# A change to a kernel

A Trainium2 kernel in raw Bass. Each change is traced through the code before it is run; then its result is given, and at the end why.

## The inputs

From the reference program:

~~~python
kernel_name = 'mk_conv_preact_d2_conv_nchw256_r2_8e9379'
~~~

The reference program's inputs, by name, type and shape:

~~~text
x: float32 [16, 128, 32, 32]
L0_conv_router_w: float32 [8, 256]
L0_conv_fused_w: float32 [1024, 16, 3, 3]
L0_conv_shared_w: float32 [128, 16, 1, 1]
L0_conv_gn_shared_g: float32 [128]
L0_conv_gn_shared_b: float32 [128]
L0_conv_expert_g: float32 [8, 128]
L0_conv_expert_b: float32 [8, 128]
L1_conv_qkv_w: float32 [384, 128]
L1_conv_qkv_b: float32 [384]
L1_conv_proj_w: float32 [128, 128]
L1_conv_proj_b: float32 [128]
L1_conv_cpb_w1: float32 [128, 2]
L1_conv_cpb_b1: float32 [128]
L1_conv_cpb_w2: float32 [8, 128]
L1_conv_dw_w: float32 [128, 1, 7, 7]
~~~

## The kernel

This version passes the check below. Parts that the changes do not touch are left out, as marked.

~~~python
from contextlib import ExitStack
import concourse.bass as bass
from concourse import mybir
F32 = mybir.dt.float32
F16 = mybir.dt.float16
BF16 = mybir.dt.bfloat16
I32 = mybir.dt.int32
U32 = mybir.dt.uint32
ALU = mybir.AluOpType
ACT = mybir.ActivationFunctionType
AX = mybir.AxisListType
B, C, H, W = 16, 128, 32, 32
PIX = H * W
HALF = PIX // 2
E = 8
TOP = 2
QD = 32
Q = C // QD
HEADS, HD = 8, 16
WS = 8
TOK = WS * WS
ROWS = H // WS
WROW = PIX // ROWS
PAIRS = (PIX // TOK) // 2
PAD = 3
HP = H + 2 * PAD
DWK = 7
TAP_RING = 3
HANK = 64
# ... lines 30 to 33 left out
GC = C // E
SH = 2 * 3 * GC
WPAD = W + 2
RUN = H * WPAD + W
WQ, WK, WV, WP, WSH = (C * n for n in range(5))
# ... lines 39 to 44 left out
SHG, SHB, BQ, BK, BV, BP = range(VEC, VEC + 6)
# ... lines 46 to 50 left out
TABLE = WS * REL * WS
TCOLS = TBL + TABLE
G_CONV, G_QKV, G_IMAGE = 6, 8, 14
SM_SETUP, SM_IMAGE = 4, PAIRS + 2
P_QK = 2
P_Y = 3
P_SILU = 5
P_X = 5
SEMS = """
w_loaded x_loaded0 x_loaded1 x_loaded2 x_loaded3
setup_dve setup_act setup_pe setup_pool setup_root
xin_loaded xn_saved rows_loaded xn_done chosen chosen_w g_ready
y_copied bn_done aggr_done squares_done sums_done sm_ready setup_read group_read group_square group_var
rstd_done coef_scale coef_shift coefs_done silu_done sum_shared sum_first xr_done
# ... lines 65 to 71 stand in the diff
        def sb(name, shape, dt=F32):
            return ctx.enter_context(nc.sbuf_tensor(name, shape, dt))
        def bank(name):
            return ctx.enter_context(nc.psum_tensor(name, [C, 512], F32))
        vt = sb("vt", [C, QD * SLOT])
        vt16 = vt[:, :].bitcast(F16).rearrange("p (i b c y) -> p i b c y", i=2, b=B, c=QD)
        pe_t = vt[:, :].rearrange("p (i b c y) -> p i b c y", i=2, b=B, c=QD)[:, :, :, :, 0:H // 2]
        vst = sb("vst", [C, 2, QD, HP], F16)
        xall = vt[:, 0:B * PIX].rearrange("p (b n) -> p b n", b=B)
# ... lines 81 to 87 stand in the diff
        xw = sb("xw", [C, PIX])
        vn = sb("vn", [C, PIX])
        vtmp = sb("vtmp", [C, PIX])
        o = sb("o", [C, PIX])
        qhl = sb("qhl", [C, 2, PIX], F16)
        khl = sb("khl", [C, 2, PIX], F16)
        kpar = sb("kpar", [C, 2, 2 * PAIRS, 2, TOK], F16)
        stack = sb("stack", [C, 3 * Q * PIX // 2])
        qs = stack[:, 0:Q * PIX // 2].bitcast(F16).rearrange("p (i n) -> p i n", i=Q)
# ... lines 97 to 102 left out
        wsel = sb("wsel", [SH, TOP, 2 * C])
        w = sb("w", [C, WCOLS])
        cc = sb("cc", [C, CCOLS])
        bias = sb("bias", [C, Q * C], F16)
# ... lines 107 to 110 left out
        gn0 = sb("gn0", [C, 2, B])
        route = sb("route", [C, B, 4])
        rnum = sb("rnum", [1, B * 4], I32)
# ... lines 114 to 134 left out
        rs = sb("rs", [B, 64])
        rb = sb("rb", [B, B, 4])
# ... lines 137 to 143 stand in the diff
        for t in (kpar[:, :, :, :, :].rearrange("p t w a m -> p (t w a m)").bitcast(F32),
                  vp[:, :, :, :].rearrange("p w i c -> p (w i c)")):
            free += [t[:, 0:PIX], t[:, PIX:2 * PIX]]
        acc = free[0:B]
        evac = [stack[:, n * PIX:(n + 1) * PIX] for n in range(2)]
# ... lines 149 to 154 left out
        xs = nc.dram_tensor("xs", [C, (H + 2) * WPAD], F32).ap()
        sq_d = nc.dram_tensor("sq_d", [2, C, PIX], F16).ap()
        sk_d = nc.dram_tensor("sk_d", [2, C, 2 * PIX], F16).ap()
        acc_d = nc.dram_tensor("acc_d", [B, C, PIX], F32).ap()
        sem = {n: ctx.enter_context(nc.semaphore(n)) for n in SEMS}
        tap_loaded = [sem[f"tap_loaded{n}"] for n in range(TAP_RING)]
# ... lines 161 to 194 stand in the diff
            xb = x.rearrange("b c h w -> c b (h w)")
            sp.dma_start(w[:, :], wa).then_inc(sem["w_loaded"], 16)
            sp.dma_start(cc[:, :], cst).then_inc(sem["w_loaded"], 16)
            sp.dma_start(tc[:, 0:TCOLS], tmp).then_inc(sem["w_loaded"], 16)
            sp.dma_start(l1s[:, :], l1).then_inc(sem["w_loaded"], 16)
            for n in range(4):
# ... lines 201 to 224 stand in the diff
                                 sq_d[t, :, n:n + HALF].rearrange("(i c) n -> c i n", i=Q)).then_inc(stacked[half], 16)
                for part, t in enumerate((0, 0, 1)):
# ... lines 227 to 250 stand in the diff
                if c == 0:
                    sp.wait_ge(sem["tap_zero"], 1)
                if c >= TAP_RING:
                    sp.wait_ge(sem["tap_lo"], c - TAP_RING + 1)
                for m in range(2):
                    src = bass.AP(dw.tensor, (QD * m + c) * 2 * DWK * HANK, [[1, QD], [HANK, 2 * DWK], [1, QD]])
                    dst = taps[QD * m:QD * m + QD, c % TAP_RING, :].rearrange("p (r x) -> p r x", x=2 * QD)
# ... lines 258 to 264 stand in the diff
                load_x1(b)
                if has1:
                    save_qk(b + 1)
                    stack_qk(b + 1, 0)
                if has2:
                    save_xr(b + 2)
                if has1:
                    stack_qk(b + 1, 1)
                else:
                    for c in range(TAP_RING):
                        load_taps(c)
                save_acc(b)
            save_xr(0)
            save_qk(0)
# ... lines 279 to 285 stand in the diff
                if b % 2:
                    sp.wait_ge(sem["pool_added"], b // 2 + 1)
                else:
                    sp.wait_ge(sem["out_done"], b + 2)
                sp.dma_start(out[b].rearrange("c h w -> c (h w)"), acc[b]).then_inc(sem["stored"], 16)
            sp.wait_ge(sem["stored"], 16 * B)
        @block.gpsimd
        def _(pool):
            pool.memset(power[:, :], -0.5)
            pool.memset(xn[:, :, :], 0.0)
            pool.memset(ct[:, :], 0.0)
            pool.memset(vst[:, :, :, :], 0.0)
            pool.memset(vp[:, :, :, :], 0.0).then_inc(sem["setup_pool"], 1)
# ... lines 299 to 334 stand in the diff
                        pool.dma_start(dst, src).then_inc(sem["rows_loaded"], 16)
            def rsqrt(j, n, count):
                pool.wait_ge(sem["group_var"], 2 * j + n + 1)
# ... lines 338 to 375 stand in the diff
            for n in range(B // 2):
                pool.wait_ge(sem["evac_done"], 2 * n + 2)
                nc.gpsimd.tensor_tensor(acc[2 * n + 1], acc[2 * n + 1], evac[n % 2],
                                        ALU.add).then_inc(sem["pool_added"], 1)
        @block.scalar
        def _(act):
            act.wait_ge(sem["setup_pe"], 1)
            act.activation(hb[:, 0:TABLE // 2], tbk[0][:, 0:TABLE // 2], ACT.Silu, scale=BN)
            act.activation(hb[:, TABLE // 2:], sbk[0][:, 0:TABLE // 2], ACT.Silu, scale=BN).then_inc(sem["setup_act"], 1)
            act.wait_ge(sem["setup_pe"], 2)
            act.activation(xw[:, 0:512], tbk[1][:, :], ACT.Sigmoid, scale=BN).then_inc(sem["setup_act"], 1)
            act.wait_ge(sem["setup_dve"], 8)
            act.activation(srs[:, B:2 * B], ssq[:, :], ACT.Sqrt).then_inc(sem["setup_act"], 1)
            for n in range(2):
                act.wait_ge(sem["setup_dve"], (14, 19)[n])
                act.activation(rs[:, 8:16], rs[:, 0:8], ACT.Exp, bias=rs[:, 16:17],
# ... lines 392 to 414 stand in the diff
                for h in range(2):
                    act.wait_ge(sem["g_ready"], u + 2 * k + h + 1)
                    act.activation(y[:, k, h * HALF:(h + 1) * HALF], g[h][:, :],
                                   ACT.Identity).then_inc(sem["y_copied"], 1)
            def silu(j, k):
                act.wait_ge(sem["coefs_done"], j + 1)
                act.activation(y[:, k, :], y[:, k, :], ACT.Silu, bias=coef[:, 1, k:k + 1],
# ... lines 422 to 428 stand in the diff
                src = xr[:, :].rearrange("p (wy r wx c) -> p wy r wx c", wy=ROWS, r=WS, wx=ROWS)
                dst = xw[:, :].rearrange("p (wy wx r c) -> p wy r wx c", wy=ROWS, r=WS, wx=ROWS)
                for wy in range(ROWS):
                    last = act.activation(dst[:, wy], src[:, wy], ACT.Identity, bias=coef2[:, 1:2],
                                          scale=coef2[:, 0:1])
                last.then_inc(sem["xw_done"], 1)
            def high_qk(b, n):
                dst, col, used, each, hi = ((qhl, BQ, "q_saved", 16, "q_hi"), (khl, BK, "k_split", 1, "k_hi"))[n]
                act.wait_ge(sem[used], each * b)
                for h in range(2):
                    act.wait_ge(sem["g_ready"], qkv_use(b) + 2 * n + h + 1)
                    act.activation(dst[:, 0, h * HALF:(h + 1) * HALF], g[h][:, :], ACT.Identity,
                                   bias=w[:, col:col + 1]).then_inc(sem[hi], 1)
            def v_out(b):
                u = qkv_use(b)
                act.wait_ge(sem["v_turned"], b)
                for h in range(2):
                    act.wait_ge(sem["g_ready"], u + 4 + h + 1)
                    act.activation(vn[:, h * HALF:(h + 1) * HALF], g[h][:, :], ACT.Identity,
                                   bias=w[:, BV:BV + 1]).then_inc(sem["v_done"], 1)
                act.wait_ge(sem["pv_done"], PAIRS * b)
                for h in range(2):
                    act.wait_ge(sem["g_ready"], u + 6 + h + 1)
                    for par in range(2):
                        rows = slice(TOK * par, TOK * par + TOK)
                        act.activation(vp[rows, PAIRS * h:PAIRS * (h + 1), :, HD * par:HD * par + HD],
                                       g[h][rows, :].rearrange("p (w i c) -> p w i c", w=PAIRS, i=Q),
                                       ACT.Identity).then_inc(sem["vp_done"], 1)
            def exponential(b, p):
                s = PAIRS * b + p
                act.wait_ge(sem["st_ready"], s + 1)
                act.wait_ge(sem["pv_done"], PAIRS * b + max(p - 1, 0))
                act.activation(pt[:, p % 2].rearrange("p w i n -> p (w i n)"), tbk[p % 2][:, :],
                               ACT.Exp).then_inc(sem["exp_done"], 1)
            def step(b, has1, has2, has3):
                if has2:
                    copy_y(b + 2, 0)
                for p in range(PAIRS):
                    if has2 and p == P_SILU:
                        silu(b + 2, 0)
# ... lines 469 to 476 stand in the diff
                    if has1 and p == 0:
# ... lines 478 to 501 stand in the diff
                               ACT.Identity).then_inc(sem["dw_copied"], 1)
            for c in range(QD):
                if c == 1:
                    act.wait_ge(sem["acc_saved"], 16 * B)
                if c % 2:
                    act.dma_start(acc[c // 2], acc_d[c // 2]).then_inc(sem["acc_loaded"], 16)
                act.wait_ge(tap_loaded[c % TAP_RING], 32 * (c // TAP_RING + 1))
                if c >= TAP_RING:
                    act.wait_ge(sem["dw_ready"], c - TAP_RING + 1)
                act.activation(taps16[0:C // 2, c % TAP_RING, 0, :], taps[0:C // 2, c % TAP_RING, :],
                               ACT.Identity).then_inc(sem["tap_hi"], 1)
# ... lines 513 to 515 left out
            for n in range(B // 2):
                if n >= 2:
                    act.wait_ge(sem["pool_added"], n - 1)
                for h in range(2):
                    act.wait_ge(sem["g_ready"], LAST_USE + 2 * (2 * n + 1) + h + 1)
                    act.activation(evac[n % 2][:, h * HALF:(h + 1) * HALF], g[h][:, :],
                                   ACT.Identity).then_inc(sem["evac_done"], 1)
        @block.vector
        def _(dve):
# ... lines 525 to 533 left out
            for b in range(B):
                dve.wait_ge(x_loaded[b // 4], 16)
                v.bn_stats(sst[:, 2 * b, :], xall[:, b, 0:HALF])
                last = v.bn_stats(sst[:, 2 * b + 1, :], xall[:, b, HALF:PIX])
            link(last)
            for b in range(B):
                last = v.bn_aggr(smv[:, b, :], sst[:, 2 * b:2 * b + 2, :].rearrange("p a s -> p (a s)"))
# ... lines 541 to 553 left out
            root, part = srs[:, B:2 * B], srs[:, 2 * B:3 * B]
# ... lines 555 to 597 left out
            src = xw[:, 0:512].rearrange("p (m h) -> p h m", h=HEADS)
            dst = bias[:, :].rearrange("p (h m) -> p h m", h=HEADS)
# ... lines 600 to 606 left out
            def group_sums(j, n, count):
# ... lines 608 to 610 left out
                v.tensor_tensor(mv[:, 0:count, 1], mv[:, 0:count, 1], sq[:, 0:count],
                                ALU.add).then_inc(sem["sums_done"], 1)
            def group_variance(j, n, count, use):
                dve.wait_ge(sem["sm_ready"], use)
                v.tensor_copy(gs[:, 0:count, :].rearrange("p k t -> p (k t)"),
                              sm[:, 0:2 * count]).then_inc(sem["group_read"], 1)
                dve.wait_ge(sem["group_read"], 2 * j + n + 1)
# ... lines 618 to 620 left out
                v.scalar_tensor_tensor(out=var[:, 0:count], in0=gs[:, 0:count, 1], scalar=EPS,
                                       in1=sq[:, 0:count], op0=ALU.add,
                                       op1=ALU.subtract).then_inc(sem["group_var"], 1)
            def y_stats(j, k):
                for h in range(2):
                    dve.wait_ge(sem["y_copied"], 6 * j + 2 * k + h + 1)
                    last = v.bn_stats(st[:, 2 * k + h, :], y[:, k, h * HALF:(h + 1) * HALF])
# ... lines 628 to 634 stand in the diff
                    dve.wait_ge(sem["aggr_done"], 2 * j + 1)
                    group_sums(j, 0, 3)
# ... lines 637 to 643 stand in the diff
                v.tensor_tensor(shift[:, :], gs[:, :, 0], coef[:, 0, :], ALU.mult).then_inc(sem["coef_shift"], 1)
# ... lines 645 to 658 stand in the diff
                    dve.wait_ge(sem["sum_shared"], j + 1)
                    v.scalar_tensor_tensor(out=xr[:, :], in0=y[:, 1, :], scalar=wk[0], in1=xr[:, :],
                                           op0=ALU.mult, op1=ALU.add).then_inc(sem["sum_first"], 1)
# ... lines 662 to 664 left out
                v.scalar_tensor_tensor(out=xr[:, :], in0=y[:, 2, :], scalar=wk[1], in1=xr[:, :],
                                       op0=ALU.mult, op1=ALU.add).then_inc(sem["xr_done"], 1)
                dve.wait_ge(sem["xr_done"], j + 1)
                for h in range(2):
# ... lines 669 to 675 stand in the diff
            def x_coefs(j):
                dve.wait_ge(sem["rstd_done"], 2 * j + 2)
# ... lines 678 to 680 left out
            def maxima(b, p):
                s = PAIRS * b + p
# ... lines 683 to 689 left out
            def outputs(b, r):
                n = ROWS * b + r
# ... lines 692 to 698 stand in the diff
                                rec[:, :].rearrange("p (x r c) -> p x r c", r=WS, x=ROWS),
                                ALU.mult).then_inc(sem["o_done"], 1)
            def low_qk(b, n):
                dst, col, hi, lo = ((qhl, BQ, "q_hi", "q_lo"), (khl, BK, "k_hi", "k_lo"))[n]
                for h in range(2):
                    part = slice(h * HALF, (h + 1) * HALF)
                    dve.wait_ge(sem[hi], 2 * b + h + 1)
                    v.scalar_tensor_tensor(out=dst[:, 1, part], in0=g[h][:, :], scalar=w[:, col:col + 1],
                                           in1=dst[:, 0, part], op0=ALU.add, op1=ALU.subtract
                                           ).then_inc(sem[lo], 1)
            def part_k(b):
                dve.wait_ge(sem["k_lo"], 2 * b + 2)
                dve.wait_ge(sem["k_saved"], 16 * b)
                for t in range(2):
                    for par in range(2):
                        last = v.tensor_scalar(kpar[:, t, :, par, :], khl[:, t, :].rearrange("p (w m) -> p w m", m=TOK),
                                               cc[:, PM + par:PM + par + 1], None, ALU.mult)
                last.then_inc(sem["k_split"], 1)
            def turn_v(b):
                dve.wait_ge(sem["v_done"], 2 * b + 2)
                dve.wait_ge(sem["vt_done"], b)
                v.transpose(vtmp[:, :].rearrange("p (c y) -> p y c", c=QD),
                            vn[:, :].rearrange("p (y x) -> p y x", x=W)[:, :, ::-1]).then_inc(sem["v_turned"], 1)
            def step(b, has1, has2, has3):
                for p in range(PAIRS):
                    s = PAIRS * b + p
                    if has2 and p == P_Y + 1:
                        group_variance(b + 2, 0, 3, sm_use(b, "gn_y"))
                    dve.wait_ge(sem["sm_ready"], sm_use(b, f"max{p}"))
                    dve.wait_ge(sem["st_ready"], s)
                    v.tensor_copy(ct[0:2 * HEADS, :], smb[0:2 * HEADS, 0:C]).then_inc(sem["ct_done"], 1)
                    if p < PAIRS - 1:
                        maxima(b, p + 1)
                    if p % 2 == 0 and p:
                        outputs(b, p // 2 - 1)
                    if has2 and p == TOP + 1:
                        y_stats(b + 2, TOP)
                    if has1 and p in (P_QK, P_QK + 1):
                        low_qk(b + 1, p - P_QK)
                    if has2 and p == P_Y + 1:
                        y_coefs(b + 2)
                    if has2 and p < TOP:
                        y_stats(b + 2, p)
                    if has1 and p == P_QK + 2:
                        part_k(b + 1)
                    if has2 and p in range(P_X, P_X + 3):
                        residual(b + 2, p - P_X)
                outputs(b, ROWS - 1)
                if has1:
                    maxima(b + 1, 0)
                    turn_v(b + 1)
                if has2:
                    group_variance(b + 2, 1, 1, sm_use(b, "gn_x"))
                for h in range(2):
                    dve.wait_ge(sem["proj_ready"], 2 * b + h + 1)
                    dve.wait_ge(sem["x1_loaded"], 16 * b + 16)
                    part = slice(h * HALF, (h + 1) * HALF)
                    v.scalar_tensor_tensor(out=x1[:, part], in0=tbk[h][:, :], scalar=btot[:, 0:1], in1=x1[:, part],
                                           op0=ALU.add, op1=ALU.add).then_inc(sem["acc_done"], 1)
                if has2:
                    x_coefs(b + 2)
# ... lines 760 to 777 left out
            residual(1, 0)
            residual(1, 1)
# ... lines 780 to 786 stand in the diff
                v.tensor_tensor(taps16[0:C // 2, r, 1, :], taps[0:C // 2, r, :], taps16[0:C // 2, r, 0, :],
                                ALU.subtract).then_inc(sem["tap_lo"], 1)
                dve.wait_ge(sem["tap_lo"], c + 1)
                v.tensor_copy(taps16[C // 2:C, r, :, :].rearrange("p t n -> p (t n)"),
                              taps16[0:C // 2, r, :, :].rearrange("p t n -> p (t n)")).then_inc(sem["tap_ready"], 1)
            def turn_back(b):
                dve.wait_ge(sem["dw_copied"], QD)
                if b >= 2:
                    dve.wait_ge(sem["g_ready"], LAST_USE + 2 * (b - 1))
                dst = (vn, vtmp)[b % 2][:, :].rearrange("p (i y x) -> p i y x", i=2, x=W)
                for half in range(2):
                    last = v.transpose(dst[:, half], pe_t[:, half, b].rearrange("p c y -> p y c"))
                last.then_inc(sem["pe_turned"], 1)
            turn_back(0)
            dve.wait_ge(sem["acc_loaded"], 16 * B)
            for b in range(B):
                if b + 1 < B:
                    turn_back(b + 1)
                for h in range(2) if b % 2 == 0 else ():
                    dve.wait_ge(sem["g_ready"], LAST_USE + 2 * b + h + 1)
                    part = slice(h * HALF, (h + 1) * HALF)
                    v.tensor_tensor(acc[b][:, part], g[h][:, :], acc[b][:, part], ALU.add).then_inc(sem["out_done"], 1)
        @block.tensor
        def _(pe):
            mm = nc.tensor.matmul
            pe.wait_ge(sem["w_loaded"], 64)
            for n, bk in enumerate((tbk[0], sbk[0])):
                at = TBL + n * TABLE // 2
                last = mm(bk[:, 0:TABLE // 2], l1s[:, :], tc[0:3, at:at + TABLE // 2], start=True, stop=True)
            last.then_inc(sem["setup_pe"], 1)
            pe.wait_ge(sem["setup_act"], 1)
            for m in range(TOK):
                at = (WS - 1 - m % WS) * REL * WS + (WS - 1 - m // WS) * WS
                for part in range(2):
                    last = mm(tbk[1][TOK * part:TOK * part + TOK, HEADS * m:HEADS * m + HEADS],
                              hb[:, at:at + TOK], w[:, CW2:CW2 + HEADS], start=True, stop=True)
            last.then_inc(sem["setup_pe"], 1)
# ... lines 824 to 827 left out
            mm(sm[0:B, 0:E], smv[:, :, 0], w[:, RWM:RWM + E], start=True, stop=False)
            mm(sm[0:B, 0:E], smv[:, :, 1], w[:, RWS:RWS + E], start=False, stop=True).then_inc(sem["sm_ready"], 1)
            pe.wait_ge(sem["setup_dve"], 28)
            mm(sm[:, 0:4 * B], tc[0:B, ONE:ONE + C], rb[:, :, :].rearrange("p b t -> p (b t)"), start=True,
               stop=True).then_inc(sem["sm_ready"], 1)
            pe.wait_ge(sem["setup_read"], 3)
# ... lines 834 to 846 stand in the diff
                        mm(g[h][:, :], w[:, WSH:WSH + C], xn[:, 1 + 16 * h:17 + 16 * h, 1:W + 1], start=True,
                           stop=True).then_inc(sem["g_ready"], 1)
                    return
                if k == 1:
                    pe.wait_ge(sem["rows_loaded"], 32 * TOP * (j + 1))
                    pe.wait_ge(sem["chosen_w"], 16 * TOP * (j + 1))
                for h in range(2):
                    pe.wait_ge(sem["y_copied"], 6 * j + 2 * (k - 1) + h + 1)
                    for dy in range(2):
                        last = mm(g[h][:, :], wsel[:, k - 1, C * dy:C * dy + C],
                                  xsh[:, k - 1, dy + 16 * h:dy + 16 * h + 16, 0:W], start=(dy == 0), stop=(dy == 1))
# ... lines 858 to 864 stand in the diff
                   start=True, stop=True).then_inc(sem["sm_ready"], 1)
# ... lines 866 to 874 stand in the diff
                for h in range(2):
                    if n:
                        pe.wait_ge(sem["q_lo"], 2 * b + h + 1)
                    mm(g[h][:, :], w[:, (WQ, WK)[n]:(WQ, WK)[n] + C], xw[:, h * HALF:(h + 1) * HALF], start=True,
                       stop=True).then_inc(sem["g_ready"], 1)
            def project_v(b):
                nat = xw[:, :].rearrange("p (wy wx r c) -> p wy r wx c", wy=ROWS, r=WS, wx=ROWS)
                for h in range(2):
                    pe.wait_ge(sem["k_lo"], 2 * b + h + 1)
                    for k in range(2):
                        last = mm(g[h][:, k * WROW:(k + 1) * WROW], w[:, WV:WV + C], nat[:, 2 * h + k],
                                  start=True, stop=True)
                    last.then_inc(sem["g_ready"], 1)
            def project_vt(b):
                wv = w[:, WV:WV + C].rearrange("p (i t c) -> p t i c", i=Q, t=2)
                for h in range(2):
                    pe.wait_ge(sem["v_done"], 2 * b + h + 1)
                    for n in range(PAIRS):
                        win = PAIRS * h + n
                        for par in range(2):
                            last = mm(g[h][TOK * par:TOK * par + TOK, n * TOK:n * TOK + TOK],
                                      xw[:, win * TOK:win * TOK + TOK], wv[:, par], start=True, stop=True)
                    last.then_inc(sem["g_ready"], 1)
            def scores(b, p):
# ... lines 899 to 903 left out
                pe.wait_ge(sem["s_max"], PAIRS * b + max(p - 1, 0))
                bk = sbk[p % 2]
                mm(bk[:, :], ident2[:, :], bias[:, :], start=True, stop=False, skip_group_check=True)
                for i in range(Q):
                    for n in range(2):
                        at = (2 * p + n) * TOK
                        last = mm(bk[TOK * n:TOK * n + TOK, C * i:C * i + C], qs[0:3 * QD, i, at:at + TOK],
                                  ks[0:3 * QD, i, 2 * at:2 * at + C], start=False, stop=(i == Q - 1), skip_group_check=True)
# ... lines 912 to 918 stand in the diff
                    mm(bk[:, i], bias[:, C * i:C * i + C], ident2[:, :], start=(i == 0), stop=False,
                       skip_group_check=True)
                for i in range(Q):
                    for n in range(2):
                        at = (2 * p + n) * TOK
                        mm(bk[:, i, n], ks[0:3 * QD, i, 2 * at:2 * at + C], qs[0:3 * QD, i, at:at + TOK],
                           start=False, stop=False, skip_group_check=True)
            def less_maxima(b, p):
# ... lines 927 to 929 left out
                for i in range(Q):
                    last = mm(bk[:, i], sel[:, C * i:C * i + C], ct[:, :], start=False, stop=(i == Q - 1),
                              skip_group_check=True)
                last.then_inc(sem["st_ready"], 1)
            def values(b, p):
# ... lines 935 to 941 left out
                for n in range(2):
                    for i in range(Q):
                        mm(pvb[QD * i:QD * i + QD, at + n * TOK:at + n * TOK + TOK], vp[:, 2 * p + n, i, :],
                           pt[:, p % 2, n, i, :], start=True, stop=True)
                for i in range(Q):
                    last = mm(pvb[QD * i:QD * i + QD, WROW + at:WROW + at + 2 * TOK], cc[:, OM:OM + QD],
                              pt[:, p % 2, :, i, :], start=True, stop=True)
                last.then_inc(sem["pv_done"], 1)
# ... lines 950 to 956 stand in the diff
                if has2:
                    convolve(b + 2, 0)
                for p in range(PAIRS):
                    if p + 1 < PAIRS:
                        scores(b, p + 1)
                    if has2 and p == P_Y + 1:
                        average(b + 2, 0, 3, AV16, PAIRS * b + p)
                    turn_maxima(b, p, has2)
                    turned_scores(b, p)
                    if p:
                        values(b, p - 1)
                    less_maxima(b, p)
                    if has2 and p < TOP:
                        convolve(b + 2, p + 1)
                    if has1 and p in (P_QK, P_QK + 1):
                        project_qk(b + 1, p - P_QK)
                if has1:
                    project_v(b + 1)
                    scores(b + 1, 0)
                values(b, PAIRS - 1)
                if has2:
                    average(b + 2, 1, 1, AV4, PAIRS * (b + 1))
                if has1:
                    project_vt(b + 1)
                pe.wait_ge(sem["o_done"], ROWS * b + ROWS)
                for h in range(2):
                    mm(tbk[h][:, :], w[:, WP:WP + C], o[:, h * HALF:(h + 1) * HALF], start=True,
                       stop=True).then_inc(sem["proj_ready"], 1)
# ... lines 985 to 993 left out
                convolve(1, k)
# ... lines 995 to 1001 stand in the diff
                    pe.wait_ge(sem["dw_copied"], c - 3)
                elif c == 0:
                    pe.wait_ge(sem["vt_saved"], 64 * B)
                elif c == 2:
# ... lines 1006 to 1008 left out
                for dy in range(DWK):
                    for t in range(2):
                        for i in range(2):
                            last = mm(bk[C // 2 * i:C // 2 * (i + 1), :], tap[:, t, i, dy, :],
                                      vt16[:, i, :, c, dy:dy + H], start=(dy == 0 and t == 0),
                                      stop=(dy == DWK - 1 and t == 1))
                last.then_inc(sem["dw_ready"], 1)
            for b in range(B):
                pe.wait_ge(sem["pe_turned"], b + 1)
                for h in range(2):
                    if b:
                        pe.wait_ge(sem["out_done" if b % 2 else "evac_done"], 2 * ((b - 1) // 2) + h + 1)
# ... lines 1021 to 1023 left out
                       stop=True).then_inc(sem["g_ready"], 1)
def _lay_out(np, a):
# ... lines 1026 to 1040 left out
    wx = np.zeros((E, 2, 3, GC, 2, C), f)
    wx[:, :, :, :, 0] = fused[:, 0:2]
    wx[:, 1, :, :, 1] = fused[:, 2]
    wx = wx.reshape(E, SH, 2 * C)
# ... lines 1045 to 1081 left out
~~~

## The check

Each version is built for the chip and then run in the instruction-level simulator with its race detector on. The run must end, and the outputs must be finite and agree with the reference within bounds. A version can fail by a data race, a semaphore race, a deadlock, NaN or inf, wrong values, a read of memory that it has not written, or a refusal by the build. The simulator fills memory that was never written with NaN and refuses most reads of bytes that still belong to an earlier tile.

## Change 1, to the kernel above

~~~diff
--- before.py
+++ after.py
@@ -65,7 +65,7 @@
 xw_done xr_saved x1_loaded q_hi k_hi q_lo k_lo q_saved k_split k_saved stacked0 stacked1
 v_done v_turned v_hi vt_done vt_saved vp_done s_ready s_max c_hi c_lo ct_done st_ready exp_done pv_done
 recip_done o_done proj_ready acc_done acc_saved
-tap_zero tap_loaded0 tap_loaded1 tap_loaded2 tap_hi tap_lo tap_ready dw_ready dw_copied pe_turned acc_loaded out_done evac_done pool_added stored settled_sp settled_pool settled_dve
+tap_zero tap_loaded0 tap_loaded1 tap_loaded2 tap_hi tap_lo tap_ready dw_ready dw_copied pe_turned acc_loaded out_done evac_done pool_added stored
 """.split()
 def program(nc, x, wa, wx, dw, l1, cst, tmp, out):
     with ExitStack() as ctx:
@@ -81,7 +81,7 @@
         xsh = sb("xsh", [SH, TOP, H + 1, WPAD])
         y = sb("y", [C, 3, PIX])
         tc = y[:, :, :].rearrange("p k n -> p (k n)")
-        xin = sb("xin", [C, PIX])
+        xin = sb("xin", [C, 2, PIX])
         xn = sb("xn", [C, H + 2, WPAD])
         xr = sb("xr", [C, PIX])
         x1 = sb("x1", [C, PIX])
@@ -137,7 +137,7 @@
         ri = sb("ri", [B, 8], U32)
         l1s = sb("l1s", [3, C])
         hb = o[:, 0:TABLE]
-        free = [y[:, n, :] for n in range(3)] + [xin[:, :], xr[:, :], x1[:, :], xw[:, :], o[:, :]]
+        free = [y[:, n, :] for n in range(3)] + [xin[:, 0, :], xr[:, :], x1[:, :], xw[:, :], o[:, :]]
         free += [t[:, :, :].rearrange("p t n -> p (t n)").bitcast(F32) for t in (qhl, khl)]
         free.append(pt[:, :, :, :, :].rearrange("p s w i n -> p (s w i n)"))
         free.append(xn[:, :, :].rearrange("p h w -> p (h w)")[:, 0:PIX])
@@ -161,34 +161,30 @@
         stacked = [sem["stacked0"], sem["stacked1"]]
         x_loaded = [sem[f"x_loaded{n}"] for n in range(4)]
         def use_base(b):
-            last = isinstance(b, int) and b == B - 1
+            last = b == B - 1
             return 2 * G_CONV + G_QKV + G_IMAGE * b - (G_CONV if last else 0)
         def conv_use(j):
-            if isinstance(j, int) and j < 2:
+            if j < 2:
                 return (G_CONV + G_QKV) * j
             return use_base(j - 2)
         def qkv_use(j):
-            if isinstance(j, int) and j == 0:
+            if j == 0:
                 return G_CONV
-            last = isinstance(j, int) and j == B - 1
+            last = j == B - 1
             return use_base(j - 1) + (0 if last else G_CONV)
         LAST_USE = use_base(B - 1)
         def small_slots(b):
             names = [f"max{p}" for p in range(PAIRS)]
-            if not (isinstance(b, int) and b >= B - 2):
+            if b < B - 2:
                 names.insert(P_Y + 1, "gn_y")
                 names.append("gn_x")
             return {n: k for k, n in enumerate(names)}
         def sm_use(b, name):
-            before = SM_IMAGE * b - (2 if isinstance(b, int) and b == B - 1 else 0)
+            before = SM_IMAGE * b - (2 if b == B - 1 else 0)
             return SM_SETUP + 5 + small_slots(b)[name] + before
-        def images(eng, step):
-            step(0, True, True, True)
-            with eng.Fori(1, B - 3) as b:
-                step(b, True, True, True)
-            step(B - 3, True, True, False)
-            step(B - 2, True, False, False)
-            step(B - 1, False, False, False)
+        def images(step):
+            for b in range(B):
+                step(b, b + 1 < B, b + 2 < B, b + 3 < B)
         block = ctx.enter_context(nc.Block())
         @block.sync
         def _(sp):
@@ -201,24 +197,18 @@
                 sp.dma_start(xall[:, 4 * n:4 * n + 4, :], xb[:, 4 * n:4 * n + 4, :]).then_inc(x_loaded[n], 16)
             def save_qk(j):
                 sp.wait_ge(sem["q_lo"], 2 * j + 2)
-                sp.sem_inc(sem["settled_sp"], 1)
-                if not (isinstance(j, int) and j == 0):
+                if j:
                     sp.wait_ge(sem["stacked1"], 96 * j)
-                    sp.sem_inc(sem["settled_sp"], 1)
                 sp.dma_start(sq_d.rearrange("t c n -> c t n"), qhl[:, :, :]).then_inc(sem["q_saved"], 16)
                 sp.wait_ge(sem["k_split"], j + 1)
-                sp.sem_inc(sem["settled_sp"], 1)
                 sp.dma_start(sk_d.rearrange("t c n -> c t n"),
                              kpar[:, :, :, :, :].rearrange("p t w a m -> p t (w a m)")).then_inc(sem["k_saved"], 16)
             def stack_qk(j, half):
                 if half == 0:
                     sp.wait_ge(sem["q_saved"], 16 * j + 16)
-                    sp.sem_inc(sem["settled_sp"], 1)
                     sp.wait_ge(sem["k_saved"], 16 * j + 16)
-                    sp.sem_inc(sem["settled_sp"], 1)
-                if not (isinstance(j, int) and j == 0):
+                if j:
                     sp.wait_ge(sem["st_ready"], PAIRS * (j - 1) + PAIRS // 2 * (half + 1))
-                    sp.sem_inc(sem["settled_sp"], 1)
                 n, m = HALF * half, 2 * HALF * half
                 for part, t in enumerate((0, 1, 0)):
                     sp.dma_start(qs[QD * part:QD * part + QD, :, n:n + HALF],
@@ -227,24 +217,20 @@
                     sp.dma_start(ks[QD * part:QD * part + QD, :, m:m + 2 * HALF],
                                  sk_d[t, :, m:m + 2 * HALF].rearrange("(i c) n -> c i n", i=Q)).then_inc(stacked[half], 16)
             def image_acc(b):
-                return acc_d[b] if isinstance(b, int) else acc_d[bass.ds(b, 1)].rearrange("b c n -> c (b n)")
+                return acc_d[b]
             def save_xr(j):
                 sp.wait_ge(sem["xr_done"], j + 1)
-                sp.sem_inc(sem["settled_sp"], 1)
                 sp.dma_start(image_acc(j), xr[:, :]).then_inc(sem["xr_saved"], 16)
             def load_x1(b):
                 sp.wait_ge(sem["acc_saved"], 16 * b)
-                sp.sem_inc(sem["settled_sp"], 1)
                 sp.wait_ge(sem["xr_saved"], 16 * b + 16)
-                sp.sem_inc(sem["settled_sp"], 1)
                 sp.dma_start(x1[:, :], image_acc(b)).then_inc(sem["x1_loaded"], 16)
             def place_v(b):
                 sp.wait_ge(sem["vt_done"], b + 1)
-                sp.sem_inc(sem["settled_sp"], 1)
                 images16 = vt[:, :].bitcast(F16).rearrange("p (i n) -> p i n", i=2)
                 for part in range(2):
                     for i in range(2):
-                        dst = images16[C // 2 * part:C // 2 * (part + 1), i, bass.ds(b * QD * HP, QD * HP)]
+                        dst = images16[C // 2 * part:C // 2 * (part + 1), i, b * QD * HP:(b + 1) * QD * HP]
                         src = vst[C // 2 * i:C // 2 * (i + 1), part, :, :].rearrange("p c y -> p (c y)")
                         sp.dma_start(dst, src).then_inc(sem["vt_saved"], 16)
             def load_taps(c):
@@ -258,7 +244,6 @@
                     sp.dma_start(dst[:, :, QD * m:QD * m + QD], src).then_inc(tap_loaded[c % TAP_RING], 16)
             def save_acc(b):
                 sp.wait_ge(sem["acc_done"], 2 * b + 2)
-                sp.sem_inc(sem["settled_sp"], 1)
                 sp.dma_start(image_acc(b), x1[:, :]).then_inc(sem["acc_saved"], 16)
             def step(b, has1, has2, has3):
                 place_v(b)
@@ -279,7 +264,7 @@
             stack_qk(0, 0)
             stack_qk(0, 1)
             save_xr(1)
-            images(sp, step)
+            images(step)
             for c in range(TAP_RING, QD):
                 load_taps(c)
             for b in range(B):
@@ -299,36 +284,32 @@
             pool.wait_ge(sem["setup_pool"], 1)
             pool.wait_ge(sem["setup_dve"], 8)
             nc.gpsimd.tensor_tensor(srs[:, 0:B], sva[:, :], power[:, :], ALU.pow).then_inc(sem["setup_pool"], 1)
-            def choose(j):
-                if isinstance(j, int) and j == 0:
+            def choose_affine(j):
+                if j == 0:
                     pool.wait_ge(sem["setup_dve"], 31)
                     pool.wait_ge(sem["setup_pool"], 1)
                 else:
-                    pool.wait_ge(sem["g_ready"], conv_use(j - 1) + G_CONV)
                     pool.wait_ge(sem["coefs_done"], j)
-                pool.sem_inc(sem["settled_pool"], 1)
                 nc.gpsimd.tensor_copy(gb[:, 0, 0:1], w[:, SHG:SHG + 1])
                 nc.gpsimd.tensor_copy(gb[:, 1, 0:1], w[:, SHB:SHB + 1])
                 for k in range(TOP):
-                    e = pool.value_load(rnum[0:1, bass.ds(4 * j + 2 + k, 1)], min_val=0, max_val=E - 1)
-                    pool.dma_start(wsel[:, k, :], wx[bass.ds(e, 1)].rearrange("e p n -> p (e n)")
-                                   ).then_inc(sem["chosen_w"], 16)
+                    e = pool.value_load(rnum[0:1, 4 * j + 2 + k:4 * j + 3 + k], min_val=0, max_val=E - 1)
                     nc.gpsimd.tensor_copy(gb[:, 0, 1 + k:2 + k], w[:, bass.ds(e + EXG, 1)])
                     last = nc.gpsimd.tensor_copy(gb[:, 1, 1 + k:2 + k], w[:, bass.ds(e + EXB, 1)])
                 last.then_inc(sem["chosen"], 1)
             def load_x(j):
-                if not (isinstance(j, int) and j == 0):
-                    pool.wait_ge(sem["sum_shared"], j)
-                    pool.sem_inc(sem["settled_pool"], 1)
-                src = x[j] if isinstance(j, int) else x[bass.ds(j, 1)]
-                src = src.rearrange("c h w -> c (h w)") if isinstance(j, int) else src.rearrange("b c h w -> c (b h w)")
-                pool.dma_start(xin[:, :], src).then_inc(sem["xin_loaded"], 16)
+                if j > 1:
+                    pool.wait_ge(sem["sum_shared"], j - 1)
+                pool.dma_start(xin[:, j % 2, :], x[j].rearrange("c h w -> c (h w)")).then_inc(sem["xin_loaded"], 16)
             def load_rows(j):
+                if j:
+                    pool.wait_ge(sem["g_ready"], conv_use(j - 1) + G_CONV)
                 pool.wait_ge(sem["xn_saved"], 16 * j + 16)
-                pool.sem_inc(sem["settled_pool"], 1)
                 for k in range(TOP):
-                    e = pool.value_load(rnum[0:1, bass.ds(4 * j + 2 + k, 1)], min_val=0, max_val=E - 1)
+                    e = pool.value_load(rnum[0:1, 4 * j + 2 + k:4 * j + 3 + k], min_val=0, max_val=E - 1)
                     size = (H + 2) * WPAD
+                    pool.dma_start(wsel[:, k, :], wx[bass.ds(e, 1)].rearrange("e p n -> p (e n)")
+                                   ).then_inc(sem["chosen_w"], 16)
                     for s in range(2):
                         src = bass.AP(xs.tensor, e * (GC * size) + s * WPAD, [[1, 3], [size, GC], [1, RUN]])
                         dst = xsh[SH // 2 * s:SH // 2 * (s + 1), k, :, :].rearrange("p h w -> p (h w)")[:, 0:RUN]
@@ -338,38 +319,37 @@
                 nc.gpsimd.tensor_tensor(rstd[:, 0:count], var[:, 0:count], power[:, 0:count],
                                         ALU.pow).then_inc(sem["rstd_done"], 1)
             def step(b, has1, has2, has3):
+                if has3:
+                    load_x(b + 3)
                 pool.wait_ge(sem["v_turned"], b + 1)
-                pool.sem_inc(sem["settled_pool"], 1)
                 pool.wait_ge(sem["vt_saved"], 64 * b)
-                pool.sem_inc(sem["settled_pool"], 1)
                 src = vtmp[:, :].rearrange("p (c y) -> p c y", c=QD)
                 rows = vst[:, :, :, PAD:PAD + H]
                 nc.gpsimd.tensor_copy(rows[:, 0], src).then_inc(sem["v_hi"], 1)
                 pool.wait_ge(sem["v_hi"], b + 1)
                 nc.gpsimd.tensor_tensor(rows[:, 1], src, rows[:, 0], ALU.subtract).then_inc(sem["vt_done"], 1)
+                if has3:
+                    load_rows(b + 3)
                 if has2:
                     rsqrt(b + 2, 0, 3)
                 if has3:
-                    choose(b + 3)
-                    load_x(b + 3)
-                if has3:
-                    load_rows(b + 3)
+                    choose_affine(b + 3)
                 if has2:
                     rsqrt(b + 2, 1, 1)
             load_x(0)
-            choose(0)
+            load_x(1)
+            choose_affine(0)
             load_rows(0)
             rsqrt(0, 0, 3)
-            choose(1)
-            load_x(1)
+            load_rows(1)
+            choose_affine(1)
+            load_x(2)
             rsqrt(0, 1, 1)
-            load_rows(1)
             rsqrt(1, 0, 3)
-            choose(2)
-            load_x(2)
+            load_rows(2)
+            choose_affine(2)
             rsqrt(1, 1, 1)
-            load_rows(2)
-            images(pool, step)
+            images(step)
             pool.wait_ge(sem["st_ready"], B * PAIRS)
             pool.memset(stack[:, 0:TAP_RING * TAPS], 0.0).then_inc(sem["tap_zero"], 1)
             pool.wait_ge(sem["acc_loaded"], 16 * B)
@@ -392,23 +372,23 @@
                                accum_out=rs[:, 17:18]).then_inc(sem["setup_act"], 1)
             def normalise(j):
                 act.wait_ge(sem["xin_loaded"], 16 * j + 16)
-                if isinstance(j, int) and j == 0:
+                if j == 0:
                     act.wait_ge(sem["setup_dve"], 9)
                     act.wait_ge(sem["setup_pool"], 1)
                     sc, sh = gn0[:, 0, 0:1], gn0[:, 1, 0:1]
                 else:
                     act.wait_ge(sem["xn_saved"], 16 * j)
-                    act.wait_ge(sem["g_ready"], conv_use(j - 1) + G_CONV)
-                    sc, sh = gn0[:, 0, bass.ds(j, 1)], gn0[:, 1, bass.ds(j, 1)]
-                act.activation(xn[:, 1:H + 1, 1:W + 1], xin[:, :].rearrange("p (y x) -> p y x", x=W), ACT.Identity, bias=sh, scale=sc).then_inc(sem["xn_done"], 1)
+                    act.wait_ge(sem["g_ready"], conv_use(j - 1) + 2)
+                    sc, sh = gn0[:, 0, j:j + 1], gn0[:, 1, j:j + 1]
+                act.activation(xn[:, 1:H + 1, 1:W + 1], xin[:, j % 2, :].rearrange("p (y x) -> p y x", x=W), ACT.Identity, bias=sh, scale=sc).then_inc(sem["xn_done"], 1)
                 act.wait_ge(sem["xn_done"], j + 1)
-                if not (isinstance(j, int) and j == 0):
+                if j:
                     act.wait_ge(sem["rows_loaded"], 32 * TOP * j)
                 act.dma_start(xs, xn[:, :, :].rearrange("p h w -> p (h w)")).then_inc(sem["xn_saved"], 16)
             def copy_y(j, k):
                 u = conv_use(j)
                 if k == 0:
-                    if isinstance(j, int) and j == 0:
+                    if j == 0:
                         act.wait_ge(sem["setup_dve"], 33)
                     else:
                         act.wait_ge(sem["xr_done"], j)
@@ -422,7 +402,7 @@
                                scale=coef[:, 0, k:k + 1]).then_inc(sem["silu_done"], 1)
             def window(j):
                 act.wait_ge(sem["coef_shift"], 2 * j + 2)
-                if not (isinstance(j, int) and j == 0):
+                if j:
                     act.wait_ge(sem["g_ready"], qkv_use(j - 1) + G_QKV)
                 else:
                     act.wait_ge(sem["setup_dve"], 33)
@@ -469,8 +449,6 @@
                     if has2 and p == P_SILU + 1:
                         silu(b + 2, 1)
                         silu(b + 2, 2)
-                    if has3 and p == PAIRS - 1:
-                        normalise(b + 3)
                     exponential(b, p)
                     if has1 and p in (P_QK, P_QK + 1):
                         high_qk(b + 1, p - P_QK)
@@ -478,24 +456,26 @@
                         window(b + 1)
                     if has2 and p < TOP:
                         copy_y(b + 2, p + 1)
+                    if has3 and p == TOP - 1:
+                        normalise(b + 3)
                 if has1:
                     v_out(b + 1)
             normalise(0)
             for k in range(3):
                 copy_y(0, k)
+            normalise(1)
             for k in range(3):
                 silu(0, k)
-            normalise(1)
             window(0)
             high_qk(0, 0)
             high_qk(0, 1)
             v_out(0)
             for k in range(3):
                 copy_y(1, k)
+            normalise(2)
             for k in range(3):
                 silu(1, k)
-            normalise(2)
-            images(act, step)
+            images(step)
             def pe_out(c):
                 act.wait_ge(sem["dw_ready"], c + 1)
                 act.activation(pe_t[:, :, :, c, :], (sbk + tbk)[c % 4][:, :].rearrange("p (b h y) -> p h b y", h=2, b=B),
@@ -628,7 +608,6 @@
                 if k == 2:
                     last.then_inc(sem["bn_done"], 1)
                     dve.wait_ge(sem["bn_done"], 2 * j + 1)
-                    dve.sem_inc(sem["settled_dve"], 1)
                     for k in range(3):
                         last = v.bn_aggr(mv[:, k, :], st[:, 2 * k:2 * k + 2, :].rearrange("p a s -> p (a s)"))
                     last.then_inc(sem["aggr_done"], 1)
@@ -637,7 +616,7 @@
             def y_coefs(j):
                 dve.wait_ge(sem["rstd_done"], 2 * j + 1)
                 dve.wait_ge(sem["chosen"], j + 1)
-                if not (isinstance(j, int) and j == 0):
+                if j:
                     dve.wait_ge(sem["silu_done"], 3 * j)
                 v.tensor_tensor(coef[:, 0, :], rstd[:, :], gb[:, 0, :], ALU.mult).then_inc(sem["coef_scale"], 1)
                 dve.wait_ge(sem["coef_scale"], 2 * j + 1)
@@ -645,14 +624,13 @@
                 dve.wait_ge(sem["coef_shift"], 2 * j + 1)
                 v.tensor_tensor(coef[:, 1, :], gb[:, 1, :], shift[:, :], ALU.subtract).then_inc(sem["coefs_done"], 1)
             def residual(j, part):
-                wk = [(route[:, j, k:k + 1] if isinstance(j, int)
-                       else route[:, :, :].rearrange("p b t -> p (b t)")[:, bass.ds(4 * j + k, 1)]) for k in range(TOP)]
+                wk = [route[:, j, k:k + 1] for k in range(TOP)]
                 if part == 0:
                     dve.wait_ge(sem["silu_done"], 3 * j + 1)
-                    if not (isinstance(j, int) and j == 0):
+                    if j:
                         dve.wait_ge(sem["xr_saved"], 16 * j)
                         dve.wait_ge(sem["xw_done"], j)
-                    v.tensor_tensor(xr[:, :], y[:, 0, :], xin[:, :], ALU.add).then_inc(sem["sum_shared"], 1)
+                    v.tensor_tensor(xr[:, :], y[:, 0, :], xin[:, j % 2, :], ALU.add).then_inc(sem["sum_shared"], 1)
                     return
                 if part == 1:
                     dve.wait_ge(sem["silu_done"], 3 * j + 2)
@@ -669,7 +647,6 @@
                     last = v.bn_stats(st[:, h, :], xr[:, h * HALF:(h + 1) * HALF])
                 last.then_inc(sem["bn_done"], 1)
                 dve.wait_ge(sem["bn_done"], 2 * j + 2)
-                dve.sem_inc(sem["settled_dve"], 1)
                 v.bn_aggr(mv[:, 0, :], st[:, 0:2, :].rearrange("p a s -> p (a s)")).then_inc(sem["aggr_done"], 1)
                 dve.wait_ge(sem["aggr_done"], 2 * j + 2)
                 group_sums(j, 1, 1)
@@ -692,7 +669,7 @@
                 dve.wait_ge(sem["pv_done"], PAIRS * b + 2 * r + 2)
                 v.reciprocal(rec[:, :], pvb[:, WROW:2 * WROW]).then_inc(sem["recip_done"], 1)
                 dve.wait_ge(sem["recip_done"], n + 1)
-                if r == 0 and not (isinstance(b, int) and b == 0):
+                if r == 0 and b:
                     dve.wait_ge(sem["acc_done"], 2 * b)
                 v.tensor_tensor(o[:, r * WROW:(r + 1) * WROW].rearrange("p (r x c) -> p x r c", r=WS, x=ROWS),
                                 pvb[:, 0:WROW].rearrange("p (x r c) -> p x r c", r=WS, x=ROWS),
@@ -780,7 +757,7 @@
             residual(1, 2)
             group_variance(1, 1, 1, SM_SETUP + 4)
             x_coefs(1)
-            images(dve, step)
+            images(step)
             for c in range(QD):
                 r = c % TAP_RING
                 dve.wait_ge(sem["tap_hi"], c + 1)
@@ -834,13 +811,13 @@
             mm(sm[:, 0:1], w[:, WP:WP + C], w[:, BV:BV + 1], start=True, stop=True).then_inc(sem["sm_ready"], 1)
             pe.wait_ge(sem["setup_dve"], 34)
             def convolve(j, k):
-                first = isinstance(j, int) and j == 0
+                first = j == 0
                 if k == 0:
                     pe.wait_ge(sem["xn_done"], j + 1)
                     for h in range(2):
-                        if isinstance(j, int) and j == 2:
+                        if j == 2:
                             pe.wait_ge(sem["y_copied"], G_CONV + 2 * TOP + h + 1)
-                        elif isinstance(j, int) and j == 1:
+                        elif j == 1:
                             pe.wait_ge(sem["vp_done"], 2 * h + 2)
                         elif not first:
                             pe.wait_ge(sem["vp_done"], 4 * (j - 2) + 2 * h + 2)
@@ -858,7 +835,7 @@
                     last.then_inc(sem["g_ready"], 1)
             def average(j, n, count, col, maxima=0):
                 pe.wait_ge(sem["sums_done"], 2 * j + n + 1)
-                if n or not (isinstance(j, int) and j == 0):
+                if n or j:
                     pe.wait_ge(sem["group_read"], 2 * j + n)
                 pe.wait_ge(sem["ct_done"], maxima)
                 mm(sm[:, 0:2 * count], cc[:, col:col + C], mv[:, 0:count, :].rearrange("p k t -> p (k t)"),
@@ -866,9 +843,9 @@
             def project_qk(b, n):
                 if n == 0:
                     pe.wait_ge(sem["xw_done"], b + 1)
-                    if isinstance(b, int) and b == B - 1:
+                    if b == B - 1:
                         pe.wait_ge(sem["vp_done"], 4 * (b - 1) + 4)
-                    elif isinstance(b, int) and b == 0:
+                    elif b == 0:
                         pe.wait_ge(sem["y_copied"], G_CONV)
                     else:
                         pe.wait_ge(sem["y_copied"], G_CONV * b + 2 * G_CONV)
@@ -912,7 +889,7 @@
                 last.then_inc(sem["s_ready"], 1)
             def turned_scores(b, p):
                 pe.wait_ge(sem["exp_done"], PAIRS * b + max(p - 1, 0))
-                if p < 2 and not (isinstance(b, int) and b == 0):
+                if p < 2 and b:
                     pe.wait_ge(sem["acc_done"], 2 * b - 1 + p)
                 bk = tbk[p % 2][:, :].rearrange("p (w i n) -> p i w n", w=2, i=Q)
                 for i in range(Q):
@@ -950,7 +927,7 @@
             def turn_maxima(b, p, has2):
                 pe.wait_ge(sem["c_lo"], PAIRS * b + p + 1)
                 pe.wait_ge(sem["ct_done"], PAIRS * b + p)
-                pe.wait_ge(sem["group_read"], min(2 * b + 4, 2 * B) if isinstance(b, int) and not has2
+                pe.wait_ge(sem["group_read"], min(2 * b + 4, 2 * B) if not has2
                            else 2 * b + 4 + (p > P_Y))
                 nc.tensor.transpose(smb[0:2 * HEADS, 0:C], cm[:, :], identb[:, :]).then_inc(sem["sm_ready"], 1)
             def step(b, has1, has2, has3):
@@ -995,7 +972,7 @@
             scores(0, 0)
             average(1, 0, 3, AV16)
             average(1, 1, 1, AV4)
-            images(pe, step)
+            images(step)
             for c in range(QD):
                 pe.wait_ge(sem["tap_ready"], c + 1)
                 if c >= 4:
~~~

### Trace

**Step 1. The hunks, in order.**
- SEMS: drops `settled_sp`, `settled_pool`, `settled_dve`.
- `xin`: becomes `[C, 2, PIX]`, 4 KiB more per partition; `free` takes `xin[:, 0, :]`.
- Slot helpers (`use_base`, `small_slots`, others): `isinstance` tests removed.
- `images`: a Python loop over 16 images replaces the `Fori`.
- sync: `settled_sp` increments go, `image_acc` and `place_v` take plain indices.
- gpsimd: `choose` becomes `choose_affine`; the `wsel` DMA moves to `load_rows`; `load_x` alternates slots with wait `sum_shared >= j - 1` for j > 1; prologue and step reordered.
- scalar: `normalise` reads `xin[:, j % 2]`, waits `conv_use(j - 1) + 2`, and runs earlier.
- vector: `settled_dve` removed, `residual` reads slot `j % 2`.
- tensor: tests on `j` and `b` only.

**Step 2. Flags and removed semaphores.** `step(b, b + 1 < B, b + 2 < B, b + 3 < B)` gives all True for b = 0..12, then (T,T,F) at 13, (T,F,F) at 14, (F,F,F) at 15. That equals the old sequence. The `settled_*` names occur only in removed `sem_inc` lines among the printed code, so no printed wait loses a producer.

**Step 3. The g_ready counts.** Prologue: image 0 convolution 6, its qkv 8, image 1 convolution 6, total 20. `conv_use(1) = 14`, `conv_use(2) = use_base(0) = 20`. A full step adds 6 + 8 = 14, and step 14 adds 8 only, so `use_base(15) = 20 + 210 - 6 = 224`. `small_slots(14)` still lacks the gn names. The counts stand.

**Step 4. Is `xn` overwritten too early?** `normalise(j)` now waits `g_ready >= conv_use(j - 1) + 2`. Only `convolve(j, 0)` reads `xn` on the PE, with two increments; k = 1 and 2 read `xsh`. The other reader is the DMA to `xs`, closed by `act.wait_ge(sem["xn_saved"], 16 * j)`. `xs` itself is rewritten after `rows_loaded >= 64 j`, all four row DMAs of every earlier image. Nothing races here.

**Step 5. `wsel`, `xsh` and `gb`.** `load_rows(j)` waits `conv_use(j - 1) + G_CONV`, the last reader of both `wsel` and `xsh`. Its DMAs give `chosen_w` 32 per image, and `16 * TOP * (j + 1)` asks for exactly all of them. The PE passed those counts for j - 1 before the last four of the six increments, so no older load is in flight. `gb` is rewritten after `coefs_done >= j`, whose instruction is the last read of `gb[:, 1]`. The first read of `gb[:, 0]` is earlier and is settled by the `coef_scale` wait.

**Step 6. Deadlock in the prologue?** ACT runs normalise(0), copy_y(0), normalise(1), silu(0). normalise(1) needs `xin_loaded` 32, `xn_saved` 16, g_ready 2 and `rows_loaded` 64; the Pool issues all its loads before it stops at `rsqrt(0, 0, 3)`. Pool `load_rows(1)` needs g_ready 6 and `xn_saved` 32, both reachable. `choose_affine(1)` needs coefs_done 1, then `load_x(2)` needs `sum_shared` 1 after silu(0). `load_rows(2)` needs g_ready 20 and `xn_saved` 48, from normalise(2), before silu(1). No cycle shows.

**Step 7. A middle step, b = 5.** Pool `load_x(8)` waits `sum_shared >= 7`, which is residual(6, 0) in step 4. Slot 0 was last read by that residual, and normalise(6) lies before it through the silu chain. ACT normalise(8) at p = 1 follows copy_y(7, 2); the Pool's earlier waits, `v_turned` 6 and `vt_saved` 320, come from step 4's end and `place_v(4)`. `load_rows(8)` then needs g_ready `conv_use(7) + 6`, which does not depend on it. At b = 12 the last load is image 15, slot 1. The cycle is free.

**Step 8. Can two `xin` loads share the semaphore in flight?** In the prologue:
`load_x(0)`
`load_x(1)`
The guard is `if j > 1: pool.wait_ge(sem["sum_shared"], j - 1)`, so neither call waits. Two Pool DMAs go out back to back, into slots 0 and 1, both `.then_inc(sem["xin_loaded"], 16)`. ACT then runs `act.wait_ge(sem["xin_loaded"], 16 * j + 16)` with j = 0, that is, 16.

Image 0's full 16 meets it. So does, for example, 8 from load 0 plus 8 from load 1, or all 16 from load 1. The DMA page of the Trainium skill says each engine posts its own +1, and that two in-flight DMAs sharing a semaphore can satisfy the earlier threshold before the earlier data lands.

**Step 9. Does anything else order load 0 before normalise(0)?** Its other waits are `setup_dve` 9 and `setup_pool` 1. They concern statistics and the Pool's memsets, and neither follows the Pool's DMA. Being on one queue does not help: the same page says completion is not FIFO per issuing engine and that engines finish independently. The old code kept `load_x(1)` behind `sum_shared >= 1`, hence after normalise(0) had consumed its 16. That ordering is gone, and nothing printed replaces it.

**Step 10. Are later loads exposed too?** `load_x(2)` waits `sum_shared >= 1`, which needs silu(0). ACT issues silu(0) after normalise(1), which waited for 32, the total of both loads. At b = 5, `sum_shared` 7 needs silu(6) in step 4, after normalise(7) took `xin_loaded` 128. Only the first pair overlaps.

**Step 11. Space and aliases.** `xin` grows by 4 KiB per partition; part of the allocation is left out, so no total can be formed. `acc[3]` becomes `xin[:, 0, :]`, still a contiguous PIX of fp32, and slot 1 is not used there. The slices `xin[:, j % 2, :]` keep `[C, PIX]`.

**Step 12. Weighing.** One fault stands: the wait for 16 on `xin_loaded` with two unordered increments outstanding. It exists on every run, at the very first `normalise`, ahead of any value error. The consequence would be a read of slot 0 not ordered with its load, but the ambiguous wait comes first, so a semaphore race is the forecast. Doubt remains over whether the detector treats two DMAs on one queue as ordered, in which case the version would pass.

Verdict before the run: it fails with a semaphore race (chance of passing: 22 in 100).

### Result

The version failed with a semaphore race.

~~~text
SemaphoreRace: Activation (I-2514) waits for semaphore $110 xin_loaded >= 16, which can be met by Pool (I-722) (incremented it to 16) and also by Pool (I-723) (incremented it to 32): on hardware the wait may pass after either.
~~~

## Trying a fix

Steps 8 and 9 found this fault: I-722 and I-723 are the Pool's load_x(0) and load_x(1), and I-2514's wait is that of normalise(0), for 16. The repair tried here is to order load 1's increment of xin_loaded after load 0's, while keeping both slots.

~~~diff
--- before.py
+++ after.py
@@ -301,4 +301,6 @@
                 if j > 1:
                     pool.wait_ge(sem["sum_shared"], j - 1)
+                if j:
+                    pool.wait_ge(sem["xin_loaded"], 16 * j)
                 pool.dma_start(xin[:, j % 2, :], x[j].rearrange("c h w -> c (h w)")).then_inc(sem["xin_loaded"], 16)
             def load_rows(j):
~~~

Load j is now issued only after all 16 * j earlier increments, so it cannot help to meet the wait for 16 in normalise(0). The new wait needs only a DMA already issued, so it adds no cycle, no count and no space. The risk is a second fault, hidden by this early stop, in the moved normalise, load_rows or wsel loads; their printed waits hold on recount, which makes a pass likely. Chance of passing: 85 in 100.

The patched version passed the check.

The run confirms that holding `load_x(1)` until load 0 has counted its 16 removes the semaphore race, and that no second fault stood behind it in the simulator; the patched version was not run on a chip. The patch cures the fault. It gives up the overlap of the first two loads, and the Pool waits there before `choose_affine(0)`. For j > 1 the `sum_shared` wait already gives that order.

## Why change 1 failed

By the DMA page of the Trainium skill, two DMAs in flight on one semaphore can together meet a threshold before the earlier one has landed. When loads count on one semaphore, an increment that a wait does not count is safe only if it is ordered after that wait or after the increments counted. Before the change `sum_shared >= 1` ordered `load_x(1)` after `normalise(0)`.

A chip could be harmed: `normalise(0)` may read parts of slot 0 before they land. Not run on a chip.

The trace in hindsight. The forecast was right, by the true cause. One example in step 8 is false: the 16 cannot all come from load 1. Every one of the 16 engines posts an increment for each load, and an engine's increment for load 1 lands only after its earlier writes, its increment for load 0 among them. The example of 8 and 8 is possible and is enough. With it step 8 decided the forecast, step 9 closed the escape that queue order or another wait might order load 0, and step 10 showed that only the first pair overlaps. The result settles the doubt in step 12: the checker does not take the shared Pool queue to order the increments of these two loads for this wait. Step 11 left the space total open because part of the allocation is not printed; the patched version passes with the same `xin`, which settles that too.

To carry over. When loads count on one semaphore, as when a buffer is doubled and a second load is issued before the first is consumed, check that each increment which a wait does not count is ordered after that wait or after the increments that it counts. Otherwise give each load in flight its own semaphore, or let the wait ask for the total of all loads that may be outstanding.
